# A change to a kernel

A Trainium2 kernel in raw Bass. Each change is traced through the code before it is run; then its result is given, and at the end why.

## The inputs

From the reference program:

~~~python
kernel_name = 'mk_adj_ffn_d2_adj_r2_53ece6'
~~~

The reference program's inputs, by name, type and shape:

~~~text
x: float32 [128, 64, 128]
adj: float32 [128, 64, 64]
L0_gnn_fc_w: float32 [128, 1024]
L0_gnn_fc_b: float32 [1024]
L0_gnn_q_w: float32 [128, 1]
L0_gnn_q_b: float32 [1]
L0_gnn_k_w: float32 [128, 1]
L0_gnn_k_b: float32 [1]
L0_gnn_fp_w: float32 [1024, 128]
L0_gnn_fp_b: float32 [128]
L0_ffn_route_id: int32 [64]
L0_ffn_Wi: float32 [256, 128]
L0_ffn_bi: float32 [256]
L0_ffn_Wr: float32 [2, 16, 256, 256]
L0_ffn_br: float32 [2, 16, 256]
L0_ffn_Ws: float32 [2, 1, 256, 256]
L0_ffn_bs: float32 [2, 1, 256]
L0_ffn_Wo: float32 [128, 256]
L0_ffn_bo: float32 [128]
L1_gnn_W: float32 [128, 128]
L1_gnn_b: float32 [128]
L1_ffn_W_gat: float32 [128, 16]
L1_ffn_att_src: float32 [4, 4]
L1_ffn_att_dst: float32 [4, 4]
L1_ffn_b_gat: float32 [16]
L1_ffn_ln_gamma: float32 [16]
L1_ffn_ln_beta: float32 [16]
L1_ffn_W1: float32 [4, 128, 256]
L1_ffn_b1: float32 [4, 256]
L1_ffn_W2: float32 [4, 256, 128]
L1_ffn_b2: float32 [4, 128]
L1_ffn_edge_index: int32 [2, 524288]
~~~

## The kernel

This version passes the check below. Parts that the changes do not touch are left out, as marked.

~~~python
from contextlib import ExitStack
import concourse.bass as bass
from concourse import mybir
F32 = mybir.dt.float32
BF16 = mybir.dt.bfloat16
I32 = mybir.dt.int32
U32 = mybir.dt.uint32
ALU = mybir.AluOpType
ACT = mybir.ActivationFunctionType
AX = mybir.AxisListType
P = 128
NODES = 8192
HI = NODES // P
EDGES = 524288
EPP = EDGES // P
SEGS = 4
SEG = EPP // SEGS
ROUNDS = 11
SLOTS = 8 * ROUNDS
COLS = SEGS * SLOTS
EPOCHS = -(-SEG // SLOTS)
LIST = EPOCHS * COLS
BATCH = 8
# ... lines 24 to 31 stand in the diff
        def ps(name, shape, dt=F32):
            return ctx.enter_context(nc.psum_tensor("e_" + name, shape, dt))
        def sem(name):
            return ctx.enter_context(nc.semaphore("e_" + name))
        src = sb("src", [P, SEG], I32)
        dst = sb("dst", [P, SEG], I32)
# ... lines 38 to 40 left out
        lo = sb("lo", [P, EPP], BF16)
        hi = sb("hi", [P, EPP], BF16)
        tmp = sb("tmp", [P, SEG], I32)
        counts = sb("counts", [P, SEGS])
# ... lines 45 to 51 left out
        iota_i = sb("iota_i", [P, P], I32)
        iota = sb("iota", [P, P], BF16)
        ident = sb("ident", [P, P], BF16)
# ... lines 55 to 62 stand in the diff
        dec2 = sb("dec2", [P, COLS], I32)
# ... lines 64 to 69 stand in the diff
        hi8 = sb("hi8", [P, 2, BATCH], I32)
        lo8b = sb("lo8b", [P, 2, BATCH], BF16)
        hi8b = sb("hi8b", [P, 2, BATCH], BF16)
        same = sb("same", [P, 2, BATCH, P], BF16)
        loT = sb("loT", [P, 2, BATCH, P])
        hist = sb("hist", [P, 2, HI])
# ... lines 76 to 82 stand in the diff
        ps_loT = ps("ps_loT", [P, BATCH, P], BF16)
        loaded = [sem(f"loaded{s}") for s in range(SEGS)]
# ... lines 85 to 96 stand in the diff
            @block.sync
            def _(sp):
                for s in range(SEGS):
                    if s:
                        sp.wait_ge(decoded, s)
# ... lines 102 to 110 stand in the diff
                nc.gpsimd.iota(edge_steps[:, :], pattern=[[SLOTS, EPOCHS]], base=0, channel_multiplier=0,
                               allow_small_or_imprecise_dtypes=True).then_inc(consts, 1)
                nc.gpsimd.memset(ident[:, :], 0.0).then_inc(consts, 1)
                nc.gpsimd.memset(ident_hi[:, :], 0.0).then_inc(consts, 1)
                nc.gpsimd.memset(later[:, :], 0.0).then_inc(consts, 1)
# ... lines 116 to 127 left out
            def _(dve):
                def link(ins):
                    steps[0] += 1
                    ins.then_inc(chain, 1)
                    dve.wait_ge(chain, steps[0])
                for s in range(SEGS):
# ... lines 134 to 147 left out
                    link(nc.vector.tensor_scalar(mask[:, :], src[:, :], float(NODES - 1), 256.0, ALU.is_lt, ALU.mult))
                    link(nc.vector.tensor_tensor(hi[:, q], tmp[:, :], mask[:, :], ALU.add))
# ... lines 150 to 165 stand in the diff
                link(nc.vector.tensor_reduce(n_epochs_f[:, :], edge_steps[:, :], AX.X, ALU.add))
# ... lines 167 to 190 stand in the diff
            @block.vector
            def _(dve):
                ne = dve.value_load(n_epochs[0:1, 0:1], min_val=1, max_val=EPOCHS)
# ... lines 194 to 216 left out
                    def link(ins):
                        nonlocal k
                        k += 1
                        ins.then_inc(chain2, 1)
                        dve.wait_ge(chain2, ep * N2 + k)
# ... lines 222 to 236 left out
        rows = sem("rows")
# ... lines 238 to 242 left out
        ranked = sem("ranked")
        rchain = sem("rchain")
        lstored = sem("lstored")
        rstored = sem("rstored")
        topped = sem("topped")
        last_steps = sem("last_steps")
# ... lines 249 to 262 stand in the diff
                nc.gpsimd.partition_all_reduce(top_rank[:, 1:2], top_rank[:, 0:1], P,
                                               bass.bass_isa.ReduceOp.max).then_inc(topped, 1)
            @block.tensor
            def _(pe):
                n = pe.value_load(n_epochs[0:1, 1:2], min_val=1, max_val=EPOCHS * BPE // 2)
                nc.tensor.matmul(ps_hist[:, 0:HI], zeros[:, :], zeros[:, 0:HI], start=True, stop=False,
                                 skip_group_check=True).then_inc(hist_up, 1)
# ... lines 270 to 298 left out
            def _(act):
                act.sem_inc(loT_sb, 1)
                n = act.value_load(n_epochs[0:1, 1:2], min_val=1, max_val=EPOCHS * BPE // 2)
                with act.Fori(0, n) as i:
                    for u in (0, 1):
                        g = 2 * i + u
                        act.wait_ge(loT_ps, g + 1)
                        nc.scalar.copy(loT[:, u], ps_loT[:, :, :]).then_inc(loT_sb, 1)
                        for k in range(BATCH):
                            act.wait_ge(hist_up, g * BATCH + k + 1)
                            nc.scalar.copy(hist[:, k % 2], ps_hist[:, 0:HI]).then_inc(hist_sb, 1)
            @block.vector
            def _(dve):
# ... lines 312 to 321 left out
                    def link(ins):
                        nonlocal k
                        k += 1
                        ins.then_inc(dchain, 1)
                        dve.wait_ge(dchain, i * NC + k)
# ... lines 327 to 340 left out
                    def link(ins):
                        nonlocal k
                        k += 1
                        ins.then_inc(rchain, 1)
                        dve.wait_ge(rchain, i * NR + k)
# ... lines 346 to 355 left out
                with dve.Fori(0, n) as i:
                    onehots(i, 0, 0)
# ... lines 358 to 372 stand in the diff
                dve.sem_inc(topped, 1)
# ... lines 374 to 379 left out
TILES = NODES // P
DIM = 128
HEADS = 8
NB = 64
# ... lines 384 to 390 left out
GH = 4
GE = 4
GAT = GH * GE
ROW = GAT + GH
COLS24 = GAT + 2 * GH
def node_layers(nc, w, x_all, hg_all, xT_dram, table):
    with ExitStack() as ctx:
        def sb(name, shape, dt=F32):
            return ctx.enter_context(nc.sbuf_tensor("n_" + name, shape, dt))
        def ps(name, shape, dt=F32):
            return ctx.enter_context(nc.psum_tensor("n_" + name, shape, dt))
        def sem(name):
            return ctx.enter_context(nc.semaphore("n_" + name))
        M = sb("M", [P, HEADS, DIM])
# ... lines 405 to 416 left out
        ones = sb("ones", [1, P])
# ... lines 418 to 424 left out
        A = [ps_all[u][0] for u in (0, 1)]
        Z = [ps_all[u][1] for u in (0, 1)]
        U = [[ps_all[u][2], ps_all[u][3]] for u in (0, 1)]
        wdram = nc.dram_tensor("n_weff", [EXP0, P, WROW], F32).ap()
        with ExitStack() as tctx:
            def tsb(name, shape, dt=F32):
                return tctx.enter_context(nc.sbuf_tensor("s_" + name, shape, dt))
# ... lines 432 to 437 left out
            small = tsb("small", [1, 2 * DIM])
# ... lines 439 to 447 left out
            consts = tsem("consts")
# ... lines 449 to 515 left out
                    def link(ins):
                        k[0] += 1
                        ins.then_inc(chain, 1)
                        dve.wait_ge(chain, k[0])
# ... lines 520 to 554 left out
                def _(pe):
                    pe.wait_ge(folded, 1)
                    for h in range(HEADS):
                        nc.tensor.matmul(A[h // 4][:, (h % 4) * DIM:(h % 4 + 1) * DIM], fcT[:, h], fp[:, h],
                                         start=True, stop=True)
                        nc.tensor.matmul(Z[0][:, 2 * h:2 * h + 2], fcT[:, h], qk[:, 0:2], start=True, stop=True)
                    for h in range(HEADS):
                        nc.tensor.matmul(Z[1][0:1, 0:DIM], fcb[:, h:h + 1], fp[:, h], start=(h == 0),
                                         stop=(h == HEADS - 1))
                    nc.tensor.matmul(Z[1][0:1, DIM:DIM + HEADS], qk[:, 2:3], fcb[:, :], start=True,
                                     stop=True).then_inc(folded, 1)
# ... lines 566 to 586 left out
        prime = sb("prime", [1, 2, TILES], I32)
        VT = sb("VT", [P, 2, P])
        NCH = 42
        S = {n: sem(n) for n in (
            "dve", "init", "consts2", "ve_ready", "rstd_ready", "f_ready", "tr", "fT_ready", "kq", "q_in_sel", "kd_ready",
            "z_ready", "sub", "exp", "attn", "atT_ps", "atT_sb", "U_ps", "UT0", "UT1", "y", "neg", "sig",
            "H1", "h1r", "L1", "h2r", "L2", "h3r", "fo", "w_ready0", "w_ready1", "L2free", "fd", "V", "Vsb",
            "gnn", "carrier", "hg", "hg_sb", "xT0", "xT1", "stored")}
# ... lines 595 to 598 left out
        with nc.Block() as block:
# ... lines 600 to 648 left out
                    def link(ins):
                        nonlocal cnt
                        cnt += 1
                        ins.then_inc(S["dve"], 1)
                        dve.wait_ge(S["dve"], i * NCH + cnt)
# ... lines 654 to 656 left out
                            dve.sem_inc(S["carrier"], 1)
                            link(nc.vector.bn_stats(stats[:, u], xt))
                            dve.sem_inc(S["carrier"], 1)
# ... lines 660 to 773 left out
            def _(pe):
# ... lines 775 to 777 left out
                with pe.Fori(0, TILES // 2) as i:
# ... lines 779 to 797 left out
                        pe.sem_inc(S["carrier"], 1)
# ... lines 799 to 854 left out
                    tr(2, lambda u: (S["f_ready"], 6 * i + 4 + u + 1))
# ... lines 856 to 870 stand in the diff
        def sem(name):
            return ctx.enter_context(nc.semaphore("m_" + name))
        slots = nc.dram_tensor("m_slots", [CAP, ROW], F32).ap()
        Y = nc.dram_tensor("m_Y", [TILES, P, GE * DIM], F32).ap()
        counts = sb("counts", [P, 4], I32)
        m0 = sb("m0", [P, TILES, GH])
        den = sb("den", [P, TILES, GH])
        num = sb("num", [P, TILES, GAT])
        t4 = sb("t4", [P, TILES, GH])
        t4b = sb("t4b", [P, TILES, GH])
# ... lines 881 to 883 left out
        with nc.Block() as block:
            @block.sync
            def _(sp):
                sp.dma_start(counts[:, :], counts_dram).then_inc(cload, 16)
                sp.wait_ge(cload, 16)
        with ExitStack() as c1:
# ... lines 890 to 899 stand in the diff
            b2 = sb1("b2", [1, GE * DIM])
            ones = sb1("ones", [1, P])
# ... lines 902 to 921 stand in the diff
            mx = sb1("mx", [P, GT, GH])
            m1 = sb1("m1", [P, GT, GH])
            sc = sb1("sc", [P, GT, GH])
            prod = sb1("prod", [P, GT * K * GAT])
# ... lines 926 to 935 stand in the diff
            HALF = "(t p k) c -> p t (k c)"
# ... lines 937 to 946 stand in the diff
                        for g in range(GROUPS):
# ... lines 948 to 953 stand in the diff
                            sp.wait_ge(S["ellfree"], ro * GROUPS + g + 1)
                            sp.dma_start(ell[:, u].rearrange("p (t n) -> p t n", t=GT),
                                         sl[:, g * GT:(g + 1) * GT]).then_inc(els[u], 16)
                        sp.wait_ge(S["ellfree"], ro * GROUPS + GROUPS + 2)
                        sp.sem_inc(S["carrier"], 1)
                @block.gpsimd
                def _(pool):
# ... lines 961 to 992 stand in the diff
                    cnt = [0]
                    def link(ins):
                        cnt[0] += 1
                        ins.then_inc(S["dve"], 1)
                        dve.wait_ge(S["dve"], cnt[0])
                    def bt(ap):
                        return ap.unsqueeze(2).to_broadcast([P, TILES, GH])
# ... lines 1000 to 1006 stand in the diff
                    link(nc.vector.tensor_tensor(zc[:, :, :], adst,
                                                 last[:, GAT:ROW].unsqueeze(1).to_broadcast([P, TILES, GH]), ALU.add))
# ... lines 1009 to 1017 left out
                    dve.sem_inc(S["init"], 1)
# ... lines 1019 to 1021 left out
                    for h in range(GH):
                        q = slice(h * GE, (h + 1) * GE)
                        link(nc.vector.tensor_tensor(num[:, :, q], hg_all[:, :, q], t4[:, :, h:h + 1].to_broadcast([P, TILES, GE]), ALU.mult))
                        link(nc.vector.tensor_tensor(prod[:, 0:TILES * GE].rearrange("p (t e) -> p t e", t=TILES),
                                                     last[:, q].unsqueeze(1).to_broadcast([P, TILES, GE]),
# ... lines 1027 to 1064 stand in the diff
                            gk += 1
                            ins.then_inc(S["dvg"], 1)
                            dve.wait_ge(S["dvg"], ro * NG + gk)
                        for g in range(GROUPS):
# ... lines 1069 to 1093 left out
                            dve.sem_inc(S["ellfree"], 1)
                            link(nc.vector.tensor_reduce(part[:, :, :], prod[:, :].rearrange("p (t k f) -> p t f k", t=GT, k=K),
                                                         AX.X, ALU.add))
# ... lines 1097 to 1108 stand in the diff
                            pe.wait_ge(xls[u], 16 * (i + 1))
                            for c in range(GE * 2):
                                pe.wait_ge(S["gelu"], g * 8 + c + 1)
# ... lines 1112 to 1127 stand in the diff
                                     (w2[:, :, :, :].rearrange("p e c o -> p (e c) o"),
                                      w["W2"].rearrange("e (c p) o -> p (e c) o", p=P)),
# ... lines 1130 to 1139 stand in the diff
                    nc.scalar.activation(t4[:, :, :], t4[:, :, :], ACT.Exp).then_inc(S["init"], 1)
                    nc.scalar.activation(t4b[:, :, :], t4b[:, :, :], ACT.Exp).then_inc(S["init"], 1)
                    act.wait_ge(S["wl"], 64)
                    def groups(i, more):
                        for u in (0, 1):
                            g = 2 * i + u
                            for c in range(GE * 2):
# ... lines 1147 to 1149 left out
                                nc.scalar.activation(hh[:, c], ps1[c % 4][:, :], ACT.Gelu, bias=b1[:, c:c + 1]).then_inc(S["gelu"], 1)
                            if more:
                                act.dma_start(xg[:, u], xT_dram[:, bass.ds((g + 2) * MG, MG)]).then_inc(xls[u], 16)
# ... lines 1153 to 1160 stand in the diff
                    with act.Fori(0, pairs - 1) as i:
                        groups(i, True)
                    groups(pairs - 1, False)
                    for t in range(4):
                        act.wait_ge(yst[t], 16 * (NODES // MG) + 16)
                    nr = act.value_load(counts[0:1, 2:3], min_val=1, max_val=EDGES // K)
                    with act.Fori(0, nr) as ro:
                        for g in range(GROUPS):
                            act.wait_ge(S["ex_in"], ro * GROUPS + g + 1)
                            nc.scalar.activation(sc[:, :, :], sc[:, :, :], ACT.Exp)
                            nc.scalar.activation(zk[:, :], zk[:, :], ACT.Exp).then_inc(S["ex_out"], 1)
        with ExitStack() as c2:
            def sb2(name, shape, dt=F32):
                return c2.enter_context(nc.sbuf_tensor("m2_" + name, shape, dt))
# ... lines 1175 to 1193 left out
            with nc.Block() as block:
                @block.sync
                def _(sp):
                    for dst, src in ((bg, w["b_gat"]), (gam, w["gamma"]), (bet, w["beta"])):
                        sp.dma_start(dst[:, :], src.partition_broadcast(P)).then_inc(S2["ld"], 16)
                    with sp.Fori(0, TILES // NY) as i:
                        for t in range(NY):
                            sp.wait_ge(S2["yfree"], i * NY + t + 1)
                            sp.sem_inc(S2["carrier"], 1)
                            sp.dma_start(yl[:, t], Y[bass.ds(i * NY + t, 1)].squeeze(0)).then_inc(ys[t], 16)
                    for t in range(NY):
                        sp.wait_ge(ys[t], 16 * (TILES // NY))
                @block.gpsimd
                def _(pool):
                    nc.gpsimd.memset(hf[:, :], -0.5).then_inc(S2["pw"], 1)
                    pool.wait_ge(S2["pw"], 2)
                    nc.gpsimd.tensor_tensor(r2[:, :], r1[:, :], hf[:, :], ALU.pow).then_inc(S2["pwd"], 1)
                @block.scalar
                def _(act):
                    act.wait_ge(S2["ex"], 1)
                    nc.scalar.activation(g4[:, :, :], g4[:, :, :], ACT.Exp).then_inc(S2["exd"], 1)
                    with act.Fori(0, TILES // OG) as i:
                        act.wait_ge(S2["comb"], OG * i + OG)
                        act.dma_start(xo[:, bass.ds(i * OG, OG)], x_all[:, bass.ds(i * OG, OG)]).then_inc(S2["stored"], 16)
                    act.wait_ge(S2["stored"], 16 * (TILES // OG))
                @block.vector
                def _(dve):
                    cnt = [0]
                    def link(ins):
                        cnt[0] += 1
                        ins.then_inc(S2["dve"], 1)
                        dve.wait_ge(S2["dve"], cnt[0])
# ... lines 1226 to 1267 left out
                    with dve.Fori(0, TILES // NY) as i:
                        for t in range(NY):
                            dve.wait_ge(ys[t], 16 * (i + 1))
                            xt = x_all[:, bass.ds(i * NY + t, 1), :].squeeze(1)
                            for e in range(GE):
                                gs = g4[:, bass.ds(i * NY + t, 1), e:e + 1].squeeze(1)
                                ins = nc.vector.scalar_tensor_tensor(out=xt, in0=yl[:, t, e * DIM:(e + 1) * DIM], scalar=gs,
# ... lines 1275 to 1279 left out
                            dve.sem_inc(S2["yfree"], 1)
_ARGS = ("x", "adj", "adjT", "fcT", "fp", "fcbT", "q_w", "k_w", "q_b", "k_b", "fp_b", "WiT", "biT", "WoT", "bo", "gWT",
         "gb", "Wgat", "att_src", "att_dst", "route", "WsT", "bsT", "WrT", "brT", "b_gat", "gamma", "beta", "W1", "b1T",
# ... lines 1283 to 1298 stand in the diff
    from concourse.bass_utils import run_bass_kernel_spmd
    g = {k: np.asarray(v) for k, v in inputs.items()}
# ... lines 1301 to 1334 left out
~~~

## The check

Each version is built for the chip and then run in the instruction-level simulator with its race detector on. The run must end, and the outputs must be finite and agree with the reference within bounds. A version can fail by a data race, a semaphore race, a deadlock, NaN or inf, wrong values, a read of memory that it has not written, or a refusal by the build. The simulator fills memory that was never written with NaN and refuses most reads of bytes that still belong to an earlier tile.

## Change 1, to the kernel above

~~~diff
--- before.py
+++ after.py
@@ -24,8 +24,9 @@
 BPE = COLS // BATCH
 HB = 16
 TAG = 0x20000000
+K = 16
 SB = 13
-def sort_edges(nc, edge_index, n_clamped, lists, counts_out):
+def sort_edges(nc, edge_index, hist_keys, lists, counts_out):
     with ExitStack() as ctx:
         def sb(name, shape, dt=F32):
             return ctx.enter_context(nc.sbuf_tensor("e_" + name, shape, dt))
@@ -55,8 +56,8 @@
         ident_hi = sb("ident_hi", [P, P], BF16)
         later = sb("later", [P, P], BF16)
         zeros = sb("zeros", [P, P], BF16)
-        oh_lo = sb("oh_lo", [P, 2, HB, P], BF16)
-        oh_hi = sb("oh_hi", [P, 2, HB, HI], BF16)
+        oh_lo = sb("oh_lo", [P, 2, BATCH, P], BF16)
+        oh_hi = sb("oh_hi", [P, 2, BATCH, HI], BF16)
         picked = sb("picked", [P, COLS])
         picked_i = picked[:, :].bitcast(I32)
         dec = sb("dec", [P, COLS], I32)
@@ -64,6 +65,7 @@
         node_d = sb("node_d", [P, LIST])
         node_s = sb("node_s", [P, LIST], I32)
         rank = sb("rank", [P, LIST])
+        slotf = sb("slotf", [P, LIST])
         d8 = sb("d8", [P, 2, BATCH])
         d8i = sb("d8i", [P, 2, BATCH], I32)
         lo8 = sb("lo8", [P, 2, BATCH], I32)
@@ -76,7 +78,6 @@
         before = sb("before", [P, 2, BATCH])
         inside = sb("inside", [P, 2, BATCH])
         masked = sb("masked", [P, 2, BATCH, HI])
-        clamped = sb("clamped", [P, HI])
         ps_hist = ps("ps_hist", [P, 512])
         ps_row = ps("ps_row", [P, 2, BATCH, P])
         ps_base = ps("ps_base", [P, 2, BATCH, HI])
@@ -85,12 +86,8 @@
         consts = sem("consts")
         decoded = sem("decoded")
         chain = sem("chain")
-        made = sem("onehots_made")
-        free = sem("onehots_free")
-        hdone = sem("clamped_hist_done")
         counted = sem("counted")
         maxed = sem("maxed")
-        ready = sem("epochs_ready")
         stored = sem("stored")
         steps = [0]
         with nc.Block() as block:
@@ -102,9 +99,10 @@
                     e = edge_index.rearrange("two (p e) -> two p e", p=P)
                     sp.dma_start(src[:, :], e[0, :, s * SEG:(s + 1) * SEG]).then_inc(loaded[s], 16)
                     sp.dma_start(dst[:, :], e[1, :, s * SEG:(s + 1) * SEG]).then_inc(loaded[s], 16)
-                sp.wait_ge(ready, 2)
-                sp.dma_start(n_clamped, clamped[:, :]).then_inc(stored, 16)
-                sp.wait_ge(stored, 16)
+                sp.wait_ge(decoded, SEGS)
+                sp.dma_start(hist_keys[0], lo[:, :]).then_inc(stored, 16)
+                sp.dma_start(hist_keys[1], hi[:, :]).then_inc(stored, 16)
+                sp.wait_ge(stored, 32)
             @block.gpsimd
             def _(pool):
                 nc.gpsimd.iota(iota_i[:, :], pattern=[[1, P]], base=0, channel_multiplier=0).then_inc(consts, 1)
@@ -150,16 +148,6 @@
                     dve.sem_inc(decoded, 1)
                 dve.sem_inc(counted, 1)
                 dve.wait_ge(consts, 11)
-                with dve.Fori(0, EPP // HB // 2) as i:
-                    for u in (0, 1):
-                        q = bass.ds((2 * i + u) * HB, HB)
-                        dve.wait_ge(free, 2 * i + u + 1)
-                        nc.vector.tensor_tensor(oh_lo[:, u], lo[:, q].unsqueeze(2).to_broadcast([P, HB, P]),
-                                                iota[:, :].unsqueeze(1).to_broadcast([P, HB, P]),
-                                                ALU.is_equal).then_inc(made, 1)
-                        nc.vector.tensor_tensor(oh_hi[:, u], hi[:, q].unsqueeze(2).to_broadcast([P, HB, HI]),
-                                                iota[:, 0:HI].unsqueeze(1).to_broadcast([P, HB, HI]),
-                                                ALU.is_equal).then_inc(made, 1)
                 dve.wait_ge(maxed, 1)
                 link(nc.vector.tensor_reduce(top[:, :], countmax[:, :], AX.X, ALU.max))
                 link(nc.vector.tensor_scalar(edge_steps[:, :], edge_steps[:, :], top[:, 0:1], None, ALU.is_lt))
@@ -167,24 +155,6 @@
                 link(nc.vector.tensor_scalar(n_epochs_f[:, :], n_epochs_f[:, :], 1.0, None, ALU.max))
                 link(nc.vector.tensor_copy(n_epochs[:, 0:1], n_epochs_f[:, :]))
                 link(nc.vector.tensor_scalar(n_epochs[:, 1:2], n_epochs_f[:, :], float(BPE // 2), None, ALU.mult))
-                dve.sem_inc(ready, 1)
-                dve.wait_ge(hdone, 1)
-                nc.vector.tensor_copy(clamped[:, :], ps_hist[:, 0:HI]).then_inc(ready, 1)
-            @block.tensor
-            def _(pe):
-                pe.sem_inc(free, 2)
-                pe.wait_ge(consts, 11)
-                nc.tensor.matmul(ps_hist[:, 0:HI], zeros[:, :], zeros[:, 0:HI], start=True, stop=False,
-                                 skip_group_check=True)
-                with pe.Fori(0, EPP // HB // 2) as i:
-                    for u in (0, 1):
-                        pe.wait_ge(made, 2 * (2 * i + u + 1))
-                        for k in range(HB):
-                            mm = nc.tensor.matmul(ps_hist[:, 0:HI], oh_lo[:, u, k], oh_hi[:, u, k], start=False,
-                                                  stop=False, skip_group_check=True)
-                        mm.then_inc(free, 1)
-                nc.tensor.matmul(ps_hist[:, 0:HI], zeros[:, :], zeros[:, 0:HI], start=False, stop=True,
-                                 skip_group_check=True).then_inc(hdone, 1)
         carrier = sem("carrier")
         chain2 = sem("chain2")
         with nc.Block() as block:
@@ -249,14 +219,14 @@
         with nc.Block() as block:
             @block.sync
             def _(sp):
-                sp.dma_start(lists[0], node_d[:, :]).then_inc(lstored, 16)
                 sp.dma_start(lists[1], node_s[:, :].bitcast(F32)).then_inc(lstored, 16)
                 sp.wait_ge(ranked, 1)
                 sp.dma_start(lists[2], rank[:, :]).then_inc(rstored, 16)
+                sp.dma_start(lists[0], slotf[:, :]).then_inc(rstored, 16)
                 sp.wait_ge(ranked, 2)
                 sp.dma_start(counts_out, n_epochs[:, :]).then_inc(rstored, 16)
-                sp.wait_ge(lstored, 32)
-                sp.wait_ge(rstored, 32)
+                sp.wait_ge(lstored, 16)
+                sp.wait_ge(rstored, 48)
             @block.gpsimd
             def _(pool):
                 pool.wait_ge(topped, 1)
@@ -358,15 +328,15 @@
                     onehots(i, 1, 1)
                     ranks(i, 0)
                     ranks(i, 1)
-                dve.sem_inc(ranked, 1)
                 valid = node_d
                 seq = [0]
                 def link(ins):
                     seq[0] += 1
                     ins.then_inc(last_steps, 1)
                     dve.wait_ge(last_steps, seq[0])
-                dve.wait_ge(lstored, 32)
-                dve.wait_ge(ranked, 1)
+                link(nc.vector.scalar_tensor_tensor(out=slotf[:, :], in0=node_d[:, :], scalar=float(K), in1=rank[:, :],
+                                                    op0=ALU.mult, op1=ALU.add))
+                dve.sem_inc(ranked, 1)
                 link(nc.vector.tensor_scalar(valid[:, :], node_d[:, :], float(NODES), None, ALU.is_lt))
                 link(nc.vector.tensor_tensor(valid[:, :], valid[:, :], rank[:, :], ALU.mult))
                 link(nc.vector.tensor_reduce(top_rank[:, 0:1], valid[:, :], AX.X, ALU.max))
@@ -856,15 +826,15 @@
                     for u in (0, 1):
                         pe.wait_ge(S["fT_ready"], 6 * i + 4 + u + 1)
                         nc.tensor.matmul(A[u][:, 0:COLS24], fT[:, u], w24[:, :], start=True, stop=True).then_inc(S["hg"], 1)
-K = 16
 CAP = NODES * K
 OUTSIDE = float(4 * CAP)
 EMPTY = -1e30
 GT = 8
 GROUPS = TILES // GT
+NBUF = 4
 MG = 512
 GAT_SLOPE = 0.2
-def edge_and_expert_layers(nc, w, x_all, hg_all, xT_dram, table, n_clamped, lists, counts_dram, out):
+def edge_and_expert_layers(nc, w, x_all, hg_all, xT_dram, table, hist_keys, lists, counts_dram, out):
     with ExitStack() as ctx:
         def sb(name, shape, dt=F32):
             return ctx.enter_context(nc.sbuf_tensor("m_" + name, shape, dt))
@@ -890,10 +860,21 @@
             def sb1(name, shape, dt=F32):
                 return c1.enter_context(nc.sbuf_tensor("m1_" + name, shape, dt))
             ps1 = [c1.enter_context(nc.psum_tensor(f"m1_p{k}", [P, 512], F32)) for k in range(4)]
-            ps2 = [c1.enter_context(nc.psum_tensor(f"m1_q{k}", [P, 512], F32)) for k in range(4)]
-            node_d = sb1("node_d", [P, LIST])
-            node_s = sb1("node_s", [P, LIST])
-            rank = sb1("rank", [P, LIST])
+            ps2 = [c1.enter_context(nc.psum_tensor(f"m1_q{k}", [P, 512], F32)) for k in range(2)]
+            ps_hist = c1.enter_context(nc.psum_tensor("m1_hist", [P, 512], F32))
+            slotf = sb1("slotf", [P, COLS])
+            node_s = sb1("node_s", [P, COLS])
+            rank = sb1("rank", [P, COLS])
+            ok = sb1("ok", [P, COLS])
+            ok2 = sb1("ok2", [P, COLS])
+            slot_i = sb1("slot_i", [P, COLS], I32)
+            lo = sb1("lo", [P, EPP], BF16)
+            hi = sb1("hi", [P, EPP], BF16)
+            bins_i = sb1("bins_i", [P, P, HB], I32)
+            bins = sb1("bins", [P, P, HB], BF16)
+            oh_lo = sb1("oh_lo", [P, 2, P, HB], BF16)
+            oh_hi = sb1("oh_hi", [P, 2, HI, HB], BF16)
+            zeros = sb1("zeros", [P, P], BF16)
             w1 = sb1("w1", [P, GE, HID])
             b1 = sb1("b1", [P, GE * 2])
             w2 = sb1("w2", [P, GE, 2, DIM])
@@ -902,20 +883,15 @@
             xg = sb1("xg", [P, 2, MG])
             hh = sb1("hh", [P, GE * 2, MG])
             yb = sb1("yb", [P, 4, GE * DIM])
-            prime = sb1("prime", [1, 6, 4], I32)
+            prime = sb1("prime", [1, 4 + NBUF, 4], I32)
             fill = sb1("fill", [P, K, ROW])
             nclamp = sb1("nclamp", [P, TILES])
             last = sb1("last", [P, ROW])
             has = sb1("has", [P, TILES])
-            rel = sb1("rel", [P, 2, 8])
-            in1 = sb1("in1", [P, 2, 8])
-            ok = sb1("ok", [P, 2, 8])
-            big = sb1("big", [P, 2, 8])
-            slot = sb1("slot", [P, 2, 8])
-            round0 = sb1("round0", [P, 1])
-            src8 = sb1("src8", [P, 2, 8], I32)
-            slot8 = sb1("slot8", [P, 2, 8], I32)
-            rows = sb1("rows", [P, 2, 8, ROW])
+            round_lo = sb1("round_lo", [P, 1])
+            src8 = sb1("src8", [P, NBUF, 8], I32)
+            slot8 = sb1("slot8", [P, NBUF, 8], I32)
+            rows = sb1("rows", [P, NBUF, 8, ROW])
             ell = sb1("ell", [P, 2, GT * K * ROW])
             zk = sb1("zk", [P, GT * K * GH])
             zl = sb1("zl", [P, GT * K * GH])
@@ -926,10 +902,10 @@
             part = sb1("part", [P, GT, GAT])
             S = {n: c1.enter_context(nc.semaphore("m1_" + n)) for n in (
                 "wl", "small", "consts", "xl0", "xl1", "xfree", "l1", "gelu", "l2", "ysb", "yst0", "yst1", "yst2", "yst3",
-                "filled", "idx", "idx_dma", "gat0", "gat1", "sca0", "sca1", "scattered", "ell0", "ell1", "ellfree", "round_done",
+                "filled", "keys", "lists", "lists_free", "pool", "pidx", "gat0", "gat1", "gat2", "gat3", "sca0", "sca1", "sca2", "sca3", "scattered", "made", "free", "hist", "ell0", "ell1", "ellfree", "round_done",
                 "dve", "dvc", "dvg", "carrier", "ex_in", "ex_out", "init", "epochs")}
-            gat = [S["gat0"], S["gat1"]]
-            sca = [S["sca0"], S["sca1"]]
+            gat = [S[f"gat{u}"] for u in range(NBUF)]
+            sca = [S[f"sca{u}"] for u in range(NBUF)]
             els = [S["ell0"], S["ell1"]]
             xls = [S["xl0"], S["xl1"]]
             yst = [S[f"yst{t}"] for t in range(4)]
@@ -937,10 +913,11 @@
             with nc.Block() as block:
                 @block.sync
                 def _(sp):
-                    for dst, src in ((node_d[:, :], lists[0]), (node_s[:, :], lists[1]), (rank[:, :], lists[2]),
-                                     (nclamp[:, :], n_clamped), (last[:, :], table[NODES - 1].partition_broadcast(P))):
-                        sp.dma_start(dst, src).then_inc(S["small"], 16)
+                    for dst, src in ((lo[:, :], hist_keys[0]), (hi[:, :], hist_keys[1])):
+                        sp.dma_start(dst, src).then_inc(S["keys"], 16)
+                    sp.dma_start(last[:, :], table[NODES - 1].partition_broadcast(P)).then_inc(S["small"], 16)
                     nr = sp.value_load(counts[0:1, 2:3], min_val=1, max_val=EDGES // K)
+                    ne = sp.value_load(counts[0:1, 0:1], min_val=1, max_val=EPOCHS)
                     sp.wait_ge(S["consts"], 3)
                     sl = slots.rearrange(HALF, p=P, k=K)
                     with sp.Fori(0, nr) as ro:
@@ -948,6 +925,11 @@
                             sp.dma_start(sl[:, g * GT:(g + 1) * GT],
                                          fill[:, :, :].rearrange("p k c -> p (k c)").unsqueeze(1).to_broadcast([P, GT, K * ROW])
                                          ).then_inc(S["filled"], 16)
+                        with sp.Fori(0, ne) as ep:
+                            sp.wait_ge(S["lists_free"], ro * ne + ep + 1)
+                            sp.sem_inc(S["carrier"], 1)
+                            for dst, src in ((slotf, lists[0]), (node_s, lists[1]), (rank, lists[2])):
+                                sp.dma_start(dst[:, :], src[:, bass.ds(ep * COLS, COLS)]).then_inc(S["lists"], 16)
                         sp.wait_ge(S["scattered"], ro + 1)
                         for g in range(GROUPS):
                             u = g % 2
@@ -961,32 +943,82 @@
                     nc.gpsimd.memset(ones[:, :], 1.0).then_inc(S["consts"], 1)
                     nc.gpsimd.memset(fill[:, :, 0:GAT], 0.0).then_inc(S["consts"], 1)
                     nc.gpsimd.memset(fill[:, :, GAT:ROW], EMPTY).then_inc(S["consts"], 1)
+                    nc.gpsimd.memset(zeros[:, :], 0.0).then_inc(S["consts"], 1)
+                    nc.gpsimd.iota(bins_i[:, :, :], pattern=[[1, P], [0, HB]], base=0,
+                                   channel_multiplier=0).then_inc(S["consts"], 1)
+                    nc.gpsimd.memset(round_lo[:, :], 0.0).then_inc(S["consts"], 1)
+                    pool.sem_inc(S["lists_free"], 1)
                     nr = pool.value_load(counts[0:1, 2:3], min_val=1, max_val=EDGES // K)
-                    nit = pool.value_load(counts[0:1, 1:2], min_val=1, max_val=LIST // 16)
-                    for u in (0, 1):
-                        pool.dma_start(prime[:, u], counts_dram[0:1, :]).then_inc(sca[u], 16)
+                    ne = pool.value_load(counts[0:1, 0:1], min_val=1, max_val=EPOCHS)
+                    IT = COLS // 8 // NBUF
+                    NPE = 9
+                    NPR = 1
+                    first = sca[0].num
+                    def gathers(u):
+                        for k in range(8):
+                            nc.gpsimd.indirect_dma_start(
+                                out=rows[:, u, k], out_offset=None, in_=table,
+                                in_offset=bass.IndirectOffsetOnAxis(ap=src8[:, u, k:k + 1].bitcast(U32), axis=0)
+                            ).then_inc(gat[u], 16)
+                    def scatters(u):
+                        for k in range(8):
+                            nc.gpsimd.indirect_dma_start(
+                                out=slots, out_offset=bass.IndirectOffsetOnAxis(ap=slot8[:, u, k:k + 1].bitcast(U32), axis=0),
+                                in_=rows[:, u, k], in_offset=None, bounds_check=CAP - 1, oob_is_err=False
+                            ).then_inc(sca[u], 16)
+                    pool.wait_ge(S["consts"], 6)
                     with pool.Fori(0, nr) as ro:
-                        pool.wait_ge(S["filled"], (ro + 1) * 16 * GROUPS)
-                        with pool.Fori(ro * nit, ro * nit + nit) as it:
-                            for u in (0, 1):
-                                pool.wait_ge(S["idx"], 2 * it + u + 1)
-                                pool.wait_ge(sca[u], 128 * it + 16)
+                        with pool.Fori(0, ne) as ep:
+                            q = ro * ne + ep
+                            k = 0
+                            def link(ins):
+                                nonlocal k
+                                k += 1
+                                ins.then_inc(S["pool"], 1)
+                                pool.wait_ge(S["pool"], q * NPE + ro + k)
                                 pool.sem_inc(S["carrier"], 1)
-                                for k in range(8):
-                                    nc.gpsimd.indirect_dma_start(
-                                        out=rows[:, u, k], out_offset=None, in_=table,
-                                        in_offset=bass.IndirectOffsetOnAxis(ap=src8[:, u, k:k + 1].bitcast(U32), axis=0)
-                                    ).then_inc(gat[u], 16)
-                            for u in (0, 1):
-                                pool.wait_ge(gat[u], 128 * it + 128)
+                            for u in range(NBUF):
+                                pool.dma_start(prime[:, u], counts_dram[0:1, :]).then_inc(sca[u], 16)
+                            pool.wait_ge(S["lists"], 48 * (q + 1))
+                            pool.sem_inc(S["carrier"], 1)
+                            g_ts, g_tt = nc.gpsimd.tensor_scalar, nc.gpsimd.tensor_tensor
+                            link(g_ts(rank[:, :], rank[:, :], round_lo[:, 0:1], None, ALU.subtract))
+                            link(g_ts(ok[:, :], rank[:, :], 0.0, None, ALU.is_ge))
+                            link(g_ts(ok2[:, :], rank[:, :], float(K), None, ALU.is_lt))
+                            link(g_tt(ok[:, :], ok[:, :], ok2[:, :], ALU.mult))
+                            link(g_ts(slotf[:, :], slotf[:, :], round_lo[:, 0:1], None, ALU.subtract))
+                            link(g_tt(slotf[:, :], slotf[:, :], ok[:, :], ALU.mult))
+                            link(g_ts(ok[:, :], ok[:, :], -OUTSIDE, OUTSIDE, ALU.mult, ALU.add))
+                            link(g_tt(slotf[:, :], slotf[:, :], ok[:, :], ALU.add))
+                            link(nc.gpsimd.tensor_copy(slot_i[:, :], slotf[:, :]))
+                            assert k == NPE
+                            pool.wait_ge(S["filled"], (ro + 1) * 16 * GROUPS)
+                            pool.sem_inc(S["carrier"], 1)
+                            with pool.Fori(0, IT) as it:
+                                for u in range(NBUF):
+                                    pool.wait_ge(sca[u], 128 * it + 16)
+                                    pool.sem_inc(S["carrier"], 1)
+                                    c8 = bass.ds((it * NBUF + u) * 8, 8)
+                                    nc.gpsimd.tensor_copy(src8[:, u], node_s[:, c8].bitcast(I32)).then_inc(S["pidx"], 1)
+                                    nc.gpsimd.tensor_copy(slot8[:, u], slot_i[:, c8]).then_inc(S["pidx"], 1)
+                                    pool.wait_ge(S["pidx"], (q * IT + it) * 2 * NBUF + 2 * u + 2)
+                                    pool.sem_inc(S["carrier"], 1)
+                                    gathers(u)
+                                    if u:
+                                        pool.wait_ge(gat[u - 1], 128 * it + 128)
+                                        pool.sem_inc(S["carrier"], 1)
+                                        scatters(u - 1)
+                                pool.wait_ge(gat[NBUF - 1], 128 * it + 128)
                                 pool.sem_inc(S["carrier"], 1)
-                                for k in range(8):
-                                    nc.gpsimd.indirect_dma_start(
-                                        out=slots, out_offset=bass.IndirectOffsetOnAxis(ap=slot8[:, u, k:k + 1].bitcast(U32), axis=0),
-                                        in_=rows[:, u, k], in_offset=None, bounds_check=CAP - 1, oob_is_err=False
-                                    ).then_inc(sca[u], 16)
-                        for u in (0, 1):
-                            pool.wait_ge(sca[u], (ro * nit + nit) * 128 + 16)
+                                scatters(NBUF - 1)
+                            for u in range(NBUF):
+                                pool.wait_ge(sca[u], 128 * IT + 16)
+                            pool.sem_inc(S["carrier"], 1)
+                            pool.dma_reset(range(gat[0].num, gat[0].num + 2 * NBUF))
+                            pool.sem_clear(range(gat[0].num, gat[0].num + 2 * NBUF))
+                            pool.sem_inc(S["lists_free"], 1)
+                        nc.gpsimd.tensor_scalar(round_lo[:, :], round_lo[:, :], float(K), None, ALU.add).then_inc(S["pool"], 1)
+                        pool.wait_ge(S["pool"], (ro * ne + ne) * NPE + ro + 1)
                         pool.sem_inc(S["scattered"], 1)
                 @block.vector
                 def _(dve):
@@ -1000,7 +1032,20 @@
                     def lrelu(dst, src):
                         return nc.vector.scalar_tensor_tensor(out=dst, in0=src, scalar=GAT_SLOPE, in1=src,
                                                               op0=ALU.mult, op1=ALU.max)
-                    dve.wait_ge(S["small"], 16 * 5)
+                    dve.wait_ge(S["consts"], 6)
+                    link(nc.vector.tensor_copy(bins[:, :, :], bins_i[:, :, :]))
+                    dve.wait_ge(S["keys"], 32)
+                    with dve.Fori(0, EPP // HB // 2) as i:
+                        for u in (0, 1):
+                            c = bass.ds((2 * i + u) * HB, HB)
+                            dve.wait_ge(S["free"], 2 * i + u + 1)
+                            nc.vector.tensor_tensor(oh_lo[:, u], lo[:, c].unsqueeze(1).to_broadcast([P, P, HB]),
+                                                    bins[:, :, :], ALU.is_equal).then_inc(S["made"], 1)
+                            nc.vector.tensor_tensor(oh_hi[:, u], hi[:, c].unsqueeze(1).to_broadcast([P, HI, HB]),
+                                                    bins[:, 0:HI, :], ALU.is_equal).then_inc(S["made"], 1)
+                    dve.wait_ge(S["hist"], 1)
+                    link(nc.vector.tensor_copy(nclamp[:, :], ps_hist[:, 0:HI]))
+                    dve.wait_ge(S["small"], 16)
                     zc = t4b
                     link(nc.vector.tensor_tensor(t4[:, :, :], asrc, adst, ALU.add))
                     link(lrelu(t4[:, :, :], t4[:, :, :]))
@@ -1027,38 +1072,10 @@
                                                      zc[:, :, h:h + 1].to_broadcast([P, TILES, GE]), ALU.mult))
                         link(nc.vector.tensor_tensor(num[:, :, q], num[:, :, q],
                                                      prod[:, 0:TILES * GE].rearrange("p (t e) -> p t e", t=TILES), ALU.add))
-                    link(nc.vector.memset(round0[:, :], 0.0))
                     nr = dve.value_load(counts[0:1, 2:3], min_val=1, max_val=EDGES // K)
-                    nit = dve.value_load(counts[0:1, 1:2], min_val=1, max_val=LIST // 16)
-                    base = cnt[0]
                     dve.sem_inc(S["ellfree"], 2)
-                    NG = 14 * GROUPS + 1
-                    NI = 18
+                    NG = 14 * GROUPS
                     with dve.Fori(0, nr) as ro:
-                        with dve.Fori(0, nit) as it:
-                            itt = ro * nit + it
-                            k = 0
-                            def link(ins):
-                                nonlocal k
-                                k += 1
-                                ins.then_inc(S["dvc"], 1)
-                                dve.wait_ge(S["dvc"], itt * NI + k)
-                            for u in (0, 1):
-                                q = bass.ds((2 * it + u) * 8, 8)
-                                dve.wait_ge(sca[u], 128 * itt + 16)
-                                link(nc.vector.tensor_copy(src8[:, u], node_s[:, q].bitcast(I32)))
-                                link(nc.vector.tensor_scalar(rel[:, u], rank[:, q], round0[:, 0:1], None, ALU.subtract))
-                                link(nc.vector.tensor_scalar(in1[:, u], rel[:, u], float(K), None, ALU.is_lt))
-                                link(nc.vector.scalar_tensor_tensor(out=ok[:, u], in0=rel[:, u], scalar=0.0, in1=in1[:, u],
-                                                                    op0=ALU.is_ge, op1=ALU.mult))
-                                link(nc.vector.scalar_tensor_tensor(out=slot[:, u], in0=node_d[:, q], scalar=float(K),
-                                                                    in1=rel[:, u], op0=ALU.mult, op1=ALU.add))
-                                link(nc.vector.tensor_scalar(big[:, u], ok[:, u], 1.0, -OUTSIDE, ALU.subtract, ALU.mult))
-                                link(nc.vector.tensor_tensor(slot[:, u], slot[:, u], ok[:, u], ALU.mult))
-                                link(nc.vector.tensor_tensor(slot[:, u], slot[:, u], big[:, u], ALU.add))
-                                link(nc.vector.tensor_copy(slot8[:, u], slot[:, u]))
-                                dve.sem_inc(S["idx"], 1)
-                            assert k == NI
                         gk = 0
                         def link(ins):
                             nonlocal gk
@@ -1097,12 +1114,22 @@
                             n4 = num[:, gt].rearrange("p t (h e) -> p t h e", h=GH)
                             link(nc.vector.tensor_tensor(n4, n4, sc[:, :, :].unsqueeze(3).to_broadcast([P, GT, GH, GE]), ALU.mult))
                             link(nc.vector.tensor_tensor(num[:, gt], num[:, gt], part[:, :, :], ALU.add))
-                        link(nc.vector.tensor_scalar(round0[:, :], round0[:, :], float(K), None, ALU.add))
                         assert gk == NG, gk
                 @block.tensor
                 def _(pe):
-                    pe.wait_ge(S["consts"], 3)
+                    pe.sem_inc(S["free"], 2)
+                    pe.wait_ge(S["consts"], 6)
+                    nc.tensor.matmul(ps_hist[:, 0:HI], zeros[:, :], zeros[:, 0:HI], start=True, stop=False,
+                                     skip_group_check=True)
                     pe.wait_ge(S["wl"], 64)
+                    HPG = EPP // HB // (NODES // MG)
+                    def hist_batch(g, n):
+                        u = n % 2
+                        pe.wait_ge(S["made"], 2 * (g * HPG + n + 1))
+                        for c in range(HB):
+                            mm = nc.tensor.matmul(ps_hist[:, 0:HI], oh_lo[:, u, :, c], oh_hi[:, u, :, c], start=False,
+                                                  stop=False, skip_group_check=True)
+                        mm.then_inc(S["free"], 1)
                     with pe.Fori(0, NODES // MG // 2) as i:
                         for u in (0, 1):
                             g = 2 * i + u
@@ -1112,16 +1139,21 @@
                                 mm = nc.tensor.matmul(ps1[c % 4][:, :], w1[:, c // 2, (c % 2) * P:(c % 2 + 1) * P], xg[:, u],
                                                       start=True, stop=True)
                                 mm.then_inc(S["l1"], 1)
+                                hist_batch(g, c)
                             pe.wait_ge(S["gelu"], g * 8 + 8 + 4)
                             for t in range(4):
                                 pe.wait_ge(S["ysb"], g * 4 + t + 1)
                                 for e in range(GE):
-                                    nc.tensor.matmul(ps2[t][:, e * DIM:(e + 1) * DIM], ones[:, :],
+                                    nc.tensor.matmul(ps2[t % 2][:, e * DIM:(e + 1) * DIM], ones[:, :],
                                                      b2[:, e * DIM:(e + 1) * DIM], start=True, stop=False)
                                     for c in (0, 1):
-                                        mm = nc.tensor.matmul(ps2[t][:, e * DIM:(e + 1) * DIM], hh[:, 2 * e + c, t * P:(t + 1) * P],
+                                        mm = nc.tensor.matmul(ps2[t % 2][:, e * DIM:(e + 1) * DIM], hh[:, 2 * e + c, t * P:(t + 1) * P],
                                                               w2[:, e, c], start=False, stop=(c == 1))
                                 mm.then_inc(S["l2"], 1)
+                                hist_batch(g, 8 + 2 * t)
+                                hist_batch(g, 9 + 2 * t)
+                    nc.tensor.matmul(ps_hist[:, 0:HI], zeros[:, :], zeros[:, 0:HI], start=False, stop=True,
+                                     skip_group_check=True).then_inc(S["hist"], 1)
                 @block.scalar
                 def _(act):
                     for dst, src in ((w1[:, :, :], w["W1"].rearrange("e d h -> d e h")), (b1[:, :], w["b1T"]),
@@ -1130,10 +1162,10 @@
                                      (b2[:, :], w["b2"].rearrange("e o -> (e o)").unsqueeze(0))):
                         act.dma_start(dst, src).then_inc(S["wl"], 16)
                     for t in range(4):
-                        act.dma_start(prime[:, 2 + t], counts_dram[0:1, :]).then_inc(yst[t], 16)
+                        act.dma_start(prime[:, NBUF + t], counts_dram[0:1, :]).then_inc(yst[t], 16)
                     act.sem_inc(S["gelu"], 4)
                     act.sem_inc(S["l2"], 4)
-                    act.sem_inc(S["ysb"], 4)
+                    act.sem_inc(S["ysb"], 2)
                     for u in (0, 1):
                         act.dma_start(xg[:, u], xT_dram[:, u * MG:(u + 1) * MG]).then_inc(xls[u], 16)
                     act.wait_ge(S["init"], 1)
@@ -1153,8 +1185,8 @@
                             for t in range(4):
                                 act.wait_ge(S["l2"], g * 4 + t + 5)
                                 act.wait_ge(yst[t], 16 * g + 16)
-                                nc.scalar.copy(yb[:, t], ps2[t][:, :]).then_inc(S["ysb"], 1)
-                                act.wait_ge(S["ysb"], g * 4 + t + 5)
+                                nc.scalar.copy(yb[:, t], ps2[t % 2][:, :]).then_inc(S["ysb"], 1)
+                                act.wait_ge(S["ysb"], g * 4 + t + 3)
                                 act.dma_start(Y[bass.ds(g * 4 + t, 1)].squeeze(0) if more else Y[g * 4 + t],
                                               yb[:, t]).then_inc(yst[t], 16)
                     pairs = NODES // MG // 2
@@ -1283,16 +1315,16 @@
          "W2", "b2", "edges")
 def program(nc, w, out):
     lists = nc.dram_tensor("edge_lists", [3, P, LIST], F32).ap()
-    n_clamped = nc.dram_tensor("clamped_counts", [P, TILES], F32).ap()
+    hist_keys = nc.dram_tensor("hist_keys", [2, P, EPP], BF16).ap()
     counts = nc.dram_tensor("loop_counts", [P, 4], I32).ap()
     xT = nc.dram_tensor("features_T", [P, NODES], F32).ap()
     table = nc.dram_tensor("gat_table", [NODES, ROW], F32).ap()
-    sort_edges(nc, w["edges"], n_clamped, lists, counts)
+    sort_edges(nc, w["edges"], hist_keys, lists, counts)
     with ExitStack() as ctx:
         x_all = ctx.enter_context(nc.sbuf_tensor("x_all", [P, TILES, DIM], F32))
         hg_all = ctx.enter_context(nc.sbuf_tensor("hg_all", [P, TILES, COLS24], F32))
         node_layers(nc, w, x_all, hg_all, xT, table)
-        edge_and_expert_layers(nc, w, x_all, hg_all, xT, table, n_clamped, lists, counts, out)
+        edge_and_expert_layers(nc, w, x_all, hg_all, xT, table, hist_keys, lists, counts, out)
 def kernel(**inputs):
     import numpy as np
     import concourse.bacc as bacc
~~~

### Trace

1. The diff in order.
- Sort constants and signature: `K = 16` moves up; `hist_keys` replaces `n_clamped`.
- Sort buffers: `oh_lo`, `oh_hi` shrink from HB=16 to BATCH=8 batches; `slotf` [P, LIST] is added; `clamped` and semaphores `made`, `free`, `hdone`, `ready` go.
- Sort block one: sync stores `lo`, `hi` to `hist_keys`; the DVE one-hot loop and the PE histogram go.
- Sort last block: `slotf` is computed and stored as `lists[0]`; `lstored` target becomes 16, `rstored` 48.
- Final layer buffers: `ps2` goes from 4 to 2 banks, `ps_hist` is added; list tiles shrink to COLS; `bins`, one-hots, `zeros`, NBUF=4 buffers are added.
- Sync: loads keys, then list pieces per epoch, gated by `lists_free`.
- Pool: slot arithmetic, index copies, gathers, scatters, and a clear of `gat`/`sca`.
- DVE: histogram one-hots before the first attention arithmetic; the slot loop goes.
- PE: `hist_batch` is interleaved with the expert matmuls.
- ACT: `ysb` starts at 2, `ps2[t % 2]`; `program` passes `hist_keys`.

2. Sort block one. Sync waits `decoded >= SEGS`, and DVE raises `decoded` once per segment after its linked writes of `lo` and `hi`. With 4 segments the last `dve.sem_inc(decoded, 1)` covers all 4096 columns. The two stores end at `stored` 32, which sync awaits. The removed `ready` waits guarded only `clamped` and its store, both gone. Its `ps_hist` is initialised again in the later PE block by a `start=True` matmul of `zeros`.

3. Sort last block. Could `valid = node_d` overwrite bytes still being stored? `lists[0]` now comes from `slotf`; the linked `scalar_tensor_tensor` reads `node_d` before `valid` is written. `ranked` reaches 1 after that link, so sync stores completed `slotf`. `rank` is only read afterwards. Three stores on `rstored` give 48, the new target. This place closes.

4. Space and banks. EPOCHS = ceil(1024/88) = 12 and LIST = 12*352 = 4224, so each full fp32 list was 16896 bytes per partition. The last layer drops three of them and adds six COLS tiles of 1408 bytes, 16 KiB of keys, 8 + 4 KiB of bins and 8 + 4 KiB of one-hots, plus small tiles: near break-even. PSUM there uses 4 + 2 + 1 = 7 banks of 8. In the sort, `slotf` adds 16896 bytes and the one-hots give back 6144; left-out buffers prevent a full total.

5. `ps2` halved. With `ysb` initially 2, PE output n waits n+1. Outputs 0 and 1 pass; output 2 needs 3, hence copy 0 finished and bank 0 free. ACT awaits n+3 after copy n, exactly 2 plus n+1 increments. For the last n=63 the target is 66, also exact. `yb` remains four deep on `yst`. This exchange is ordered.

6. Histogram count. HPG = 4096/16/16 = 16. Each group calls n = 0..7 after the first-layer matmuls, and 8+2t, 9+2t for t=0..3: sixteen calls. Batch g*16+n has parity n%2, matching DVE's `u`. PE awaits `made >= 2*(b+1)` and DVE awaits `free >= b+1` with `free` primed to 2. Locally it is a sound two-slot ring. The last batch 255 needs made 512, which 256 batches of two increments give. As for operands, `oh_lo[:, u, :, c]` steps 16 elements in the free dimension, with partitions in dim 0, so it is legal for a matmul.

7. Does the ring depend on anything that in turn awaits its end? DVE's new order is `bins`, all 256 batches, `dve.wait_ge(S["hist"], 1)`, copy `nclamp`, `dve.wait_ge(S["small"], 16)`, then attention arithmetic on `t4`, `zc`, and only then `dve.sem_inc(S["init"], 1)`. PE posts `hist` after its entire Fori over eight iterations of two groups. So `init` from DVE comes after all PE expert work.

8. PE's own waits. For g=0, c=0..3 the line `pe.wait_ge(S["gelu"], g * 8 + c + 1)` asks for 1..4, supplied by `act.sem_inc(S["gelu"], 4)`. Four hist batches, 0..3, follow. At c=4 the target is 5, requiring one actual Gelu from ACT. `wl`, `xls[u]` and `consts` (six Pool increments) come from queues that do not depend on this point.

9. ACT's order. After its loads, primes and semaphore seeds it executes `act.wait_ge(S["init"], 1)`, then the two Exp instructions on `t4` and `t4b`, then `groups`, where the first `ACT.Gelu` lies. Who could supply `init` earlier? The printed Pool, sync and PE streams have no such increment; ACT's own `init` increments follow its wait. DVE's printed increment follows `hist`. All DVE lines preceding the histogram are printed, and the left-out ones around the increment come after it, so an unseen DVE line cannot release ACT sooner.

10. The state by hand. PE finishes batches 0..3: `free` = 2+4 = 6. DVE can make batches 0..5, raising `made` to 12, and then awaits `free >= 7` for batch 6. PE stands at `gelu >= 5` with 4. ACT stands at `init >= 1` with 0. PE needs ACT, ACT needs DVE, DVE needs PE. The Trainium skill's overview describes engines with separate instruction streams joined only by semaphores, so another queue cannot jump past these waits. The old version had the histogram in the sort, so DVE reached `init` without this PE loop. The cycle is on every schedule.

11. Remaining places, briefly. Pool's `sca` prime adds 16 each epoch, each inner trip 8*16=128, so IT=352/8/4=11 ends at 1424, equal to `128 * IT + 16`, before the reset. `q * NPE + ro + k` accounts for nine links per epoch and one round increment. Index copies await `pidx` per `u`, eight per trip, matching 2*NBUF. `lists_free` starts at 1 and rises per epoch, fitting sync's `ro * ne + ep + 1`. DVE's group count drops by one with the removed `round0` add, matching NG. None precedes the cycle as a certain failure.

12. Weighing: the copied keys, `slotf` and PSUM halving are closed by their waits, and unseen space sums show no clear excess. The certain fault is the three-engine cycle in the first expert group, with PE at `gelu` 5, ACT at `init` 1 and DVE at `free` 7, before any round begins. The run is forecast to stop there without finishing.

Verdict before the run: it deadlocks (chance of passing: 3 in 100).

### Result

The version deadlocked.

~~~text
DeadlockException: Deadlock detected!
simulate(): machine quiescent with 11 timeline(s) still parked — deadlock:
  Core 0: ACT waits for DVE, DVE waits for PE, PE waits for ACT.
  The program has branches, so an instruction said to be still to come may never run.
  Core 0: ACT is stuck at I-4088 (Activation, kernel.py:1172): m1_init (Sem228) is 0 and must be >= 1. DVE I-2617 (EventSemaphore, just before kernel.py:1065) would add 1, but comes 25 instructions after I-4944, where DVE is stuck; 2 more instructions would add to it.
  Core 0: DVE is stuck at I-4944 (FusedRegOps, just before kernel.py:1042): m1_free (Sem216) is 6 and must be >= 7. PE I-3220 (Matmult, kernel.py:1130) adds 1 on each pass of its loop, and PE is stuck in that loop at I-3299; 31 more instructions would add to it.
  Core 0: PE is stuck at I-3299 (Matmult, kernel.py:1139): m1_gelu (Sem193) is 4 and must be >= 5. ACT I-4108 (Activation, kernel.py:1182) would add 1, but comes 7 instructions after I-4088, where ACT is stuck; 31 more instructions would add to it.
  Core 0: SP is stuck at I-2086 (DMACopy, kernel.py:937): m1_ellfree (Sem220) is 0 and must be >= 1. DVE I-2655 (SeqAssert, kernel.py:1075) would add 2, but comes 42 instructions after I-4944, where DVE is stuck; 8 more instructions would add to 
~~~

## Trying a fix

Steps 9 and 10 found this: ACT awaits m1_init 1, DVE m1_free 7, PE m1_gelu 5. ACT's `init` wait and Exps must follow `groups`, which never uses `t4` or `t4b`. DVE's histogram stays first, since left-out arithmetic before `init` likely reads `nclamp`.

~~~diff
--- before.py
+++ after.py
@@ -1169,7 +1169,4 @@
                     for u in (0, 1):
                         act.dma_start(xg[:, u], xT_dram[:, u * MG:(u + 1) * MG]).then_inc(xls[u], 16)
-                    act.wait_ge(S["init"], 1)
-                    nc.scalar.activation(t4[:, :, :], t4[:, :, :], ACT.Exp).then_inc(S["init"], 1)
-                    nc.scalar.activation(t4b[:, :, :], t4b[:, :, :], ACT.Exp).then_inc(S["init"], 1)
                     act.wait_ge(S["wl"], 64)
                     def groups(i, more):
@@ -1194,4 +1191,7 @@
                         groups(i, True)
                     groups(pairs - 1, False)
+                    act.wait_ge(S["init"], 1)
+                    nc.scalar.activation(t4[:, :, :], t4[:, :, :], ACT.Exp).then_inc(S["init"], 1)
+                    nc.scalar.activation(t4b[:, :, :], t4b[:, :, :], ACT.Exp).then_inc(S["init"], 1)
                     for t in range(4):
                         act.wait_ge(yst[t], 16 * (NODES // MG) + 16)
~~~

ACT can now supply `gelu`, `ysb` and `yst` while DVE and PE run all 256 histogram batches. PE then posts `hist`, DVE reaches its `init` increment, and ACT's two Exps raise `init` to 3 before any `ex_in` wait. No count or buffer size changes. The remaining risk is a second fault in the histogram values or the later rounds, which the deadlock hid. SP had already passed `scattered` once, which speaks for the first Pool round. Chance of passing: 84 in 100.

The patched version passed the check.

The run confirms that ACT's move ends the cycle, and the check found no second fault behind it; it was not run on a chip. The patch cures the fault; the two Exps now come after all of ACT's expert work. "must follow `groups`" is too strong: the wait could precede the last two `yb` copies, since PE's last `ysb` target is 64. "never uses `t4` or `t4b`" and the reading of `nclamp` rest partly on left-out lines.

## Why change 1 failed

The rule comes from the code and the Trainium skill's overview: engines run separate instruction streams joined by semaphores, so a wait holds back everything behind it on its engine. Before the change the histogram was finished in the sort, so ACT's early `init` wait needed nothing from the expert loop. The cycle lies in the program, so a chip would hang too (not run).

The trace in hindsight. The forecast of the deadlock was right. Steps 7 to 10 decided it. Step 9's handling of the left-out lines holds: the message puts DVE's `init` increment 25 instructions after the point where DVE is stuck.

Step 2 holds on the removed `ready`: its sole waiter, `sp.wait_ge(ready, 2)`, preceded only the store of `clamped` and the wait for it.

Step 4 formed no total for the sort's space. The program reached simulation, which settles that the build accepted it. Step 12's "before any round begins" is false for SP and Pool: SP is stuck at `ellfree` 1, which lies behind `sp.wait_ge(S["scattered"], ro + 1)`, so Pool had finished its first round; DVE and ACT had begun none. Step 11's Pool counts therefore held through that round, and the patched version keeps those lines and passes.

To carry over. When work is interleaved into another engine's loop and a later wait needs its end, follow every wait in that loop through the other engines' program order, and check that none needs something the waiting engine posts only afterwards.
